# Multi-head cross-attention with low-rank-adapted query, key-value and output projections, eight batches

A Trainium2 kernel in raw Bass, and a series of changes to it. Each change is traced through the code, then its result is given.

Each engine runs its own hand-ordered program, and only semaphores order one engine against another. Sync moves data by DMA, the Tensor engine does the matrix products into PSUM banks, and the Scalar engine does the exponentials and many of the high parts of the split operands. The Vector engine does maxima, low parts and normalization, and Pool splits inputs, places maxima and builds stacked operands. Work is cut into slots: batch 0 runs slots up to 34, each middle batch runs 32 slots from slot 3, and the last batch mixes attention with folding the output weights and the first output products. Inside the slots, wait counts grow linearly with the batch number, while ring positions and banks do not depend on it.

## The inputs

The reference program's inputs, by name, type and shape:

~~~text
x: float32 [8, 256, 1024]
ctx_4096: float32 [8, 256, 1024]
L0_xattn_Wq: float32 [1024, 1024]
L0_xattn_Aq: float32 [1024, 16]
L0_xattn_Bq: float32 [16, 1024]
L0_xattn_Wk: float32 [1024, 256]
L0_xattn_Ak: float32 [1024, 16]
L0_xattn_Bk: float32 [16, 256]
L0_xattn_Wv: float32 [1024, 256]
L0_xattn_Av: float32 [1024, 16]
L0_xattn_Bv: float32 [16, 256]
L0_xattn_Wo: float32 [1024, 1024]
L0_xattn_Ao: float32 [1024, 16]
L0_xattn_Bo: float32 [16, 1024]
~~~

## The kernel

This version passes the check below. Parts that the changes do not touch are left out, as marked.

~~~python
from contextlib import ExitStack
import concourse.bass as bass
from concourse import mybir
P = 128
NB = 8
S = 256
D = 1024
KT = D // P
HD = 32
NG = 8
GH = 4
KV = NG * HD
R = 4
LORA_SCALE = 2.0
SCORE_SCALE = float(HD) ** -0.5
SLOTS = 4 * NG
AHEAD = 4
RING = 4
M_ROWS = 8
TURN = 1
LORA_O_SLOTS = (18, 19, 20, 22, 23, 24, 26, 27, 28)
SPLIT_SLOTS = ((3, 7, 8, 11), (3, 8, 12, 16))
LOW_SLOTS = (15, 16, 18, 19)
FIRST_SPLIT = (29, 30, 31, 32)
KM = 3 * HD + M_ROWS
FIRST = 3
GROUP_MM = 3 * KT
FILL = 9
DMA = 16
F32 = mybir.dt.float32
F32R = mybir.dt.float32r
ALU = mybir.AluOpType
ACT = mybir.ActivationFunctionType
AXIS = mybir.AxisListType.X
PROLOGUE = [("k", 0, 0), ("k", 1, 0), ("q", 0, 0), ("v", 0, 0), ("q", 1, 0), ("q", 2, 0),
            ("q", 3, 0), ("v", 1, 0)]
PRO_V = 3
PRO_Q = (2, 4, 5, 6)
BODY = [("q", 4, 0), ("q", 5, 0), ("q", 6, 0), ("q", 7, 0), ("k", 0, 1), ("k", 1, 1),
        ("q", 0, 1), ("q", 1, 1), ("q", 2, 1), ("q", 3, 1), ("v", 0, 1), ("v", 1, 1)]
LAST = [g for g in BODY if g[2] == 0]
PRO = len(PROLOGUE)
PER = len(BODY)
SPLITS_PER = sum(g[0] != "v" for g in BODY)
SPLITS_PRO = sum(g[0] != "v" for g in PROLOGUE)
assert PER * GROUP_MM == SLOTS * FILL
FOLD_KV, FOLD_Q, FOLD_O = 0, KT, 3 * KT
FOLDS = 5 * KT
WARM_UP = 32
FOLD_SLOTS = (4, 5, 8, 9, 12, 13, 16, 17) + tuple(range(20, 28))
LAST_FILL = 6
OUT_SLOT = 18
OUT_STEPS = (2, 2, 5, 5, 5, 5, 5, 5, 5, 5, 4, 6, 6, 6, 6, 6, 6, 6, 6)
assert sum(OUT_STEPS) == 4 * GROUP_MM
OUT_ROWS = (24, 29, 33, 37)
EARLY, EARLY_FILL = 6, 7
PRODUCTS = (("A11", "B11", 0), ("S4", "B22", 1), ("S2", "T2", 6), ("A12", "B21", 7), ("S3", "T3", 2),
            ("S1", "T1", 3), ("A22", "T4", 4))
P1, P3, P6, P2, P7, P5, P4 = range(7)
ADDED = ("S1", "S2", "S4", "S3")
T1_SLOTS = (30, 30, 31, 31, 33, 33, 34, 34, 35, 36, 36, 37)
WEAVE = (((),) + ((("v", 3),),) * 3 + ((("q", 3),),) * 3 + ((("q", 6),),)
         + ((("q", 9),), (("v", 9),), (("v", 6), ("n", 3)), (("n", 9),), (("n", 9),), (("n", 9),), (("n", 9),), (("n", 9),)))
W_RING = 10
KV_ROWS, Q_ROWS = 96, 80
SUM_RING = 4
def xattn(nc, xt, ct, xn, wq, wkv, wo, akv, bkv, aq, bq, a4o, b4o, out):
    with ExitStack() as ctx:
        def sb(name, shape, dt):
            return ctx.enter_context(nc.sbuf_tensor(name, shape, dt))
        def sem(name):
            return ctx.enter_context(nc.semaphore(name))
        w_hl = [sb("w_hi", [P, KT, D], F32R), sb("w_lo", [P, KT, D], F32R)]
        wkv_both = sb("wkv_both", [P, 2, KT, 2 * KV], F32R)
        x_both = sb("x_both", [P, 2, KT, S], F32R)
        c_both = sb("c_both", [P, 2, KT, S], F32R)
# ... lines 77 to 102 left out
        w_raw_o = [stage[:, 512 * i:512 * (i + 1)] for i in range(4)] + [raw[:, i, :] for i in range(4)]
        def rows_of(tile, rows):
            return tile[0:rows].rearrange("p a b -> p (a b)")
        stack_a = [rows_of(q_stack[:, 0], KV_ROWS), rows_of(q_stack[:, 2], Q_ROWS)]
# ... lines 107 to 115 left out
        added_room = dict(zip(ADDED, [t[:].rearrange("p a b -> p (a b)") for t in (v_new, v_sb, ctx_stage, scales)]))
        wo_forms = {"B11": [t[:, 0:4, :] for t in wkv_hl], "B21": [t[:, 4:8, :] for t in wkv_hl],
                    "B12": [t[:, 0:4, 512:1024] for t in w_hl], "B22": [t[:, 4:8, 512:1024] for t in w_hl],
                    "T1": [t[:].rearrange("p (a b) n -> p a (b n)", b=2) for t in c_hl],
                    "T2": [t[:, 0:4, 512:1024] for t in w_hl],
                    "T3": [w_hl[1][:, 4 * i:4 * i + 4, 0:512] for i in range(2)],
                    "T4": [t[:].rearrange("p (a b) n -> p a (b n)", b=2) for t in x_hl]}
        t3_raw = w_sum
        t1_raw, t2_raw = (probs_t[:, i].rearrange("p a b n -> p (a b n)").rearrange("p (a n) -> p a n", a=4)
                          for i in range(2))
        t4_raw = t1_raw
        u2, u3 = (t2_raw[:, i, :] for i in range(2))
        x_rows = [stage[:, D * i:D * (i + 1)] for i in range(2)]
        out_rows = [raw[:, 2 * i:2 * i + 2, :].rearrange("p a b -> p (a b)") for i in range(2)]
        banks = ctx.enter_context(nc.psum_tensor("banks", [P, 8, 512], F32))
        score_banks = [banks[:, i, :] for i in (0, 1, 5)]
        st_bank = [banks[:, 2 + i, :] for i in range(2)]
        ctx_bank = banks[:, 4, 0:S]
        proj_bank = [banks[:, 6 + i, :] for i in range(2)]
        q_dram = nc.dram_tensor("q_parts", [4, 2, P, S], F32, kind="Internal").ap()
        k_dram = nc.dram_tensor("k_parts", [2, 2, P, S], F32, kind="Internal").ap()
        r_dram = nc.dram_tensor("r_rows", [2, GH, S], F32, kind="Internal").ap()
        ctx_dram = nc.dram_tensor("context", [NB, NG, P, S], F32, kind="Internal").ap()
# ... lines 139 to 207 left out
        def score_bank(s):
            return score_banks[s % SLOTS % 30 % 3]
        def bank_freed(s):
            i = s % SLOTS
            return s - (2 if i < 2 else 5 if i == 2 else 3) + 1
        def split_number(i, n):
            return n * SPLITS_PER + (SPLITS_PRO + sum(g[0] != "v" for g in BODY[:i]))
        def end_slot(i, last=False):
            return FIRST + (GROUP_MM * (i + 1) - 1) // (LAST_FILL if last else FILL)
        def fold_tile(f):
            base = FOLD_Q if f < FOLD_O else FOLD_O
            return (f - base) % KT, (f - base) // KT
        def w_raw_of(f):
            return w_raw[f % W_RING] if f < FOLD_O else w_raw_o[f % 4 + 4 * (f >= FOLD_O + KT)]
        def lora_o_ready(engine):
            engine.wait_ge(lora_ready, 2)
            engine.wait_ge(lora_b_ready, 4)
        def w_landed(f):
            if f < FOLD_O:
                return w_in[f % W_RING], DMA * (f // W_RING + 1)
            return wo_in[f % 4], DMA * ((f - FOLD_O) // 4 + 1)
        def pe_adds(f):
            return f < FOLD_Q or f in (FOLD_Q + 1, FOLD_Q + 3, FOLD_Q + 5, FOLD_Q + 7, FOLD_Q + 8, FOLD_Q + 12)
        def sums_to(f):
            return sum(not pe_adds(i) for i in range(f + 1))
        def adds_to(f):
            return sum(pe_adds(i) for i in range(f + 1))
        def sum_of(f):
            return w_sum[:, (sums_to(f) - 1) % SUM_RING, :]
        def lows_done(engine, f):
            engine.wait_ge(w_lo_dve, adds_to(f))
            if sums_to(f):
                engine.wait_ge(w_lo_pool, sums_to(f))
        def fold_bank(f):
            return banks[:, f % 4, :] if f < FOLD_O else proj_bank[f - FOLD_O not in (2, 3, 6, 7)]
        def w_piece(f, part):
            if f < FOLD_Q:
                return wkv_hl[part][:, f, :]
# ... lines 246 to 248 left out
            return w_hl[part][:, kt, 512 * half:512 * (half + 1)]
        def wo_piece(part, kt, half):
            return w_hl[part][:, kt, 512:1024] if half else wkv_hl[part][:, kt, :]
        def fold_chunks(s):
            return [FOLD_O + FOLD_SLOTS.index(s)] if s in FOLD_SLOTS else []
        def out_group(s):
            i = s - OUT_SLOT
            return range(sum(OUT_STEPS[:i]), sum(OUT_STEPS[:i + 1])) if 0 <= i < len(OUT_STEPS) else ()
        def first_out_bank(j):
            return proj_bank[j == 2]
        def out_bank(n):
            return banks[:, 2 + n, :]
        def product_bank(p):
            return banks[:, PRODUCTS[p][2], :]
        def products_to(v, p):
            return 7 * (v - 2) + p + 1
        def quarter(raw_tile, name):
            i, j = int(name[1]) - 1, int(name[2]) - 1
            return raw_tile.rearrange("p a (h n) -> p a h n", h=2)[:, 2 * j:2 * j + 2, :, P * i:P * (i + 1)]
# ... lines 268 to 272 left out
        def added(name):
            return added_room[name].rearrange("p (a h n) -> p a h n", a=2, h=2)
        def form(p, part):
            return form_room[p][:, 512 * part:512 * (part + 1)].rearrange("p (a h n) -> p a h n", a=2, h=2)
        def row_quarter(rows, i, l):
            return rows[i - 1][:, 512 * (l - 1):512 * l]
        def need(engine, semaphore, value):
            if not isinstance(value, int) or value > 0:
                engine.wait_ge(semaphore, value)
        @block.sync
        def _(sp):
            def wait(semaphore, value):
                sp.wait_ge(semaphore, value)
                if not isinstance(value, int):
                    sp.sem_inc(sp_waits, 1)
            def load_inputs(src, b, j):
                sp.dma_start(raw[:, j, :], src[b, :, 2 * S * j:2 * S * (j + 1)]).then_inc(raw_in[j], DMA)
# ... lines 290 to 361 left out
            def send_early(g):
                send_q(g, PRO_Q[g] + 1)
# ... lines 364 to 396 left out
                def put_rows(g):
                    wait(turned_out, unit0 + (g + 2))
                    sp.dma_start(r_dram[g % 2], turned_sb[KM:KM + GH, (g + 1) % 2]).then_inc(r_stored[g % 2], DMA)
# ... lines 400 to 473 left out
                def late_loads(*chunks):
                    for i in chunks:
                        load_w(FOLD_O + i)
# ... lines 477 to 536 left out
            def store_first(h):
                wait(o_out, 3 + h)
                sp.dma_start(out[0, P * h:P * (h + 1), :], x_rows[h]).then_inc(out_stored[h], DMA)
            def load_rows(v, h):
                sp.dma_start(x_rows[h], xn[v, P * h:P * (h + 1), :]).then_inc(rows_in[h], DMA)
# ... lines 542 to 562 left out
            for n, (h, half) in enumerate(((0, 0), (1, 1), (0, 1), (1, 0))):
                cols = slice(512 * half, 512 * (half + 1))
                wait(o_out, 4 * (NB - 1) + n + 1)
                sp.dma_start(out[NB - 1, P * h:P * (h + 1), cols], out_rows[h][:, cols]).then_inc(out_stored[h], DMA)
            for h in range(2):
                wait(out_stored[h], DMA * (NB + 2))
        @block.gpsimd
        def _(pool):
            for i, (tile, value) in enumerate(((ident, 1.0), (half_ident, 0.5))):
                nc.gpsimd.memset(tile[:], 0.0).then_inc(ident_zero, 1)
                pool.wait_ge(ident_zero, i + 1)
                nc.gpsimd.affine_select(out=tile[:], in_=tile[:], compare_op=ALU.not_equal, fill=value,
                                        base=0, pattern=[[-1, P]],
                                        channel_multiplier=1).then_inc(ident_ready, 1)
            def w_low(f):
                pool.wait_ge(w_hi_done, f + 1)
                nc.gpsimd.tensor_tensor(w_piece(f, 1), sum_of(f), w_piece(f, 0),
                                        ALU.subtract).then_inc(w_lo_pool, 1)
            def stack_lows(n):
                rows = slice(32, KV_ROWS - 32) if n == 0 else slice(32, 48)
                b_rows = slice(64, KV_ROWS) if n == 0 else slice(64, Q_ROWS)
                pool.wait_ge(stack_hi_act, 2 * n + 1)
                nc.gpsimd.tensor_tensor(stack_b[n][b_rows], b_raw[n][b_rows], stack_b[n][b_rows],
                                        ALU.subtract).then_inc(stack_lo_pool, 1)
                pool.wait_ge(stack_lo_pool, 2 * n + 1)
                pool.wait_ge(stack_hi_act, 2 * n + 2)
                nc.gpsimd.tensor_tensor(stack_a[n][rows, 512:], a_raw[n][1][rows], stack_a[n][rows, 512:],
                                        ALU.subtract).then_inc(stack_lo_pool, 1)
                pool.wait_ge(stack_lo_pool, 2 * n + 2)
            nc.gpsimd.memset(max_parts[:], 0.0).then_inc(consts_ready, 1)
            nc.gpsimd.memset(ones[:], 1.0).then_inc(consts_ready, 1)
            nc.gpsimd.memset(head_mask[:], 0.0).then_inc(consts_zero, 1)
            for i in range(2):
                pool.wait_ge(consts_zero, i + 1)
                nc.gpsimd.affine_select(out=head_mask[:], in_=head_mask[:], compare_op=ALU.not_equal,
                                        fill=1.0, base=-(3 * HD + GH * i), pattern=[[-1, GH]],
                                        channel_multiplier=1).then_inc(consts_ready if i else consts_zero, 1)
            pool.wait_ge(consts_ready, 3)
            nc.gpsimd.memset(k_stack[3 * HD:KM].bitcast(F32), -1.0).then_inc(consts_ready, 1)
            pool.wait_ge(consts_ready, 4)
            stack_lows(0)
            stack_lows(1)
            for f in range(FOLD_Q, FOLD_O):
                if not pe_adds(f):
                    w_low(f)
            pool.wait_ge(w_lo_pool, sums_to(FOLD_O - 1))
            def input_high(parts, j, fills, hi_done, hi_count):
                hi = parts[0][:, 2 * j:2 * j + 2, :].rearrange("p a b -> p (a b)")
                pool.wait_ge(raw_in[j], fills * DMA)
                nc.gpsimd.tensor_tensor(hi, raw[:, j, :], ones[:, 0:1].broadcast_to([P, 2 * S]),
                                        ALU.mult).then_inc(hi_done, 1)
                pool.wait_ge(hi_done, hi_count)
            def next_high(b, j):
                input_high(x_hl, j, b * 2 + 4, x_hi_done, b * 4 + (j + 5))
            def input_split(parts, j, fills, hi_done, hi_count, ready):
                cols = [t[:, 2 * j:2 * j + 2, :].rearrange("p a b -> p (a b)") for t in parts]
                input_high(parts, j, fills, hi_done, hi_count)
                nc.gpsimd.tensor_tensor(cols[1], raw[:, j, :], cols[0], ALU.subtract).then_inc(ready, 1)
                pool.wait_ge(ready, hi_count)
            def build_stack_o(step):
                o_a, o_b, a_dst, b_dst = stage[:, 0:D], stage[:, D:2 * D], *lora_o
                if step == 0:
                    pool.wait_ge(lora_in[2], DMA * 2)
                if step < 3:
                    raw_part, part, i = ((o_b, b_dst, step), (o_b, b_dst, step), (o_a, a_dst, 0))[step]
                    cols = slice(512 * i, 512 * (i + 1))
                    nc.gpsimd.tensor_tensor(part[:, cols], raw_part[:, cols], ones[:, 0:1].broadcast_to([P, 2 * S]),
                                            ALU.mult).then_inc(lora_o_part, 1)
                    pool.wait_ge(lora_o_part, step + 1)
                    if step == 2:
                        pool.wait_ge(lora_hi_act, 1)
                else:
                    kind, i = divmod(step - 3, 2)
                    rows = (slice(32, 64), slice(96, 128), slice(64, 128))[kind]
                    raw_part, part = (o_b, b_dst) if kind < 2 else (o_a, a_dst)
                    cols = slice(512 * i, 512 * (i + 1))
                    nc.gpsimd.tensor_tensor(part[rows, cols], raw_part[rows, cols], part[rows, cols], ALU.subtract
                                            ).then_inc(lora_b_ready if kind < 2 else lora_ready, 1)
                    pool.wait_ge(*((lora_b_ready, step - 2) if kind < 2 else (lora_ready, step - 6)))
            def place_max(b, u, hp):
                rows, heads = slice(3 * HD, KM), slice(2 * hp, 2 * hp + 2)
                if hp == 0:
                    pool.wait_ge(turned_out, b * NG + (u + 1))
                nc.gpsimd.tensor_tensor(q_stack[rows, u % RING, heads],
                                        turned_sb[rows, u % 2].unsqueeze(1).broadcast_to([M_ROWS, 2, S]),
                                        head_mask[rows, heads].unsqueeze(2).broadcast_to([M_ROWS, 2, S]),
                                        ALU.mult).then_inc(max_placed, 1)
                pool.wait_ge(max_placed, b * (2 * NG) + (2 * u + hp + 1))
            def slot(b, s, first, last):
                u, c = divmod(s, 4)
                if s == 14 and not last:
                    pool.wait_ge(proj_mm, b * PER + (PRO + BODY.index(("q", 7, 0)) + 1))
                    next_high(b, 0)
                if c == TURN and u >= 0 and not (last and u >= NG):
                    for hp in range(2):
                        place_max(b, u, hp)
                if last:
                    for f in fold_chunks(s - 1):
                        w_low(f)
                        pool.wait_ge(w_lo_pool, sums_to(f))
                if s in SPLIT_SLOTS[last]:
                    j = SPLIT_SLOTS[last].index(s)
                    if j == 0:
                        pool.wait_ge(proj_mm, b * PER + PRO)
                    input_split(c_hl, j, b * 2 + 3, c_hi_done, b * 4 + (j + 5), c_ready)
                if s == 5:
                    pool.wait_ge(proj_out, b * PER + PRO)
                    need(pool, ctx_mm, b * NG)
                    nc.gpsimd.tensor_tensor(v_sb[:], v_new[:], ones[:, 0:2].unsqueeze(2).broadcast_to([P, 2, KV]), ALU.mult).then_inc(v_moved, 1)
                    pool.wait_ge(v_moved, b + 1)
                if 14 < s < 18 and not last:
                    next_high(b, s - 14)
                if first and s in LORA_O_SLOTS:
                    build_stack_o(LORA_O_SLOTS.index(s))
            for s in range(FIRST + SLOTS):
                slot(0, s, True, False)
            for b in range(1, NB - 1):
                for s in range(FIRST, FIRST + SLOTS):
                    slot(b, s, False, False)
            for s in range(FIRST, SLOTS + 2):
                slot(NB - 1, s, False, True)
            def add_forms(v):
                def a(name):
                    return quarter(ctx_raw[v % 2], name)
                pool.wait_ge(ctx_in[v % 2], (v + 1) // 2 * 2 * DMA)
                pool.wait_ge(form_lo, products_to(v - 1, P5))
                for n, (name, one, two, op) in enumerate((
                        ("S1", a("A21"), a("A22"), ALU.add), ("S2", added("S1"), a("A11"), ALU.subtract),
                        ("S4", a("A12"), added("S2"), ALU.subtract), ("S3", a("A11"), a("A21"), ALU.subtract))):
                    nc.gpsimd.tensor_tensor(added(name), one, two, op).then_inc(form_added, 1)
                    pool.wait_ge(form_added, 4 * (v - 2) + n + 1)
            def add_rows(v):
                def add(i, l, what):
                    x = row_quarter(x_rows, i, l)
                    nc.gpsimd.tensor_tensor(x, x, what, ALU.add).then_inc(rows_added, 1)
                pool.wait_ge(copied, v - 1)
                pool.wait_ge(rows_in[0], (v + 1) * DMA)
# ... lines 700 to 713 left out
        def _(act):
            def high(parts, j, done, fills):
                act.wait_ge(raw_in[j], fills * DMA)
                nc.scalar.activation(parts[0][:, 2 * j:2 * j + 2, :].rearrange("p a b -> p (a b)"),
                                     raw[:, j, :], ACT.Copy).then_inc(done, 1)
            def w_high(f):
                if pe_adds(f):
                    act.wait_ge(fold_mm, f + 1)
                    nc.scalar.activation(w_piece(f, 0), fold_bank(f), ACT.Copy,
                                         scale=LORA_SCALE).then_inc(w_hi_done, 1)
                else:
                    act.wait_ge(w_summed, sums_to(f))
                    nc.scalar.activation(w_piece(f, 0), sum_of(f), ACT.Copy).then_inc(w_hi_done, 1)
            def proj_high(kind, i, bank, group_id, stored):
                act.wait_ge(proj_mm, group_id + 1)
                if kind == "q":
                    if stored is not None:
# ... lines 731 to 757 left out
            def build_stack(n):
                act.wait_ge(lora_in[n], DMA * 3)
                nc.scalar.activation(stack_b[n], b_raw[n], ACT.Copy).then_inc(stack_hi_act, 1)
                nc.scalar.activation(stack_a[n][:, 512:], a_raw[n][1], ACT.Copy).then_inc(stack_hi_act, 1)
            def build_stack_o():
                act.wait_ge(lora_in[2], DMA * 2)
                nc.scalar.activation(lora_o[0][:, 512:], stage[:, 512:D], ACT.Copy).then_inc(lora_hi_act, 1)
            def w_highs(*folds):
                for f in folds:
                    w_high(FOLD_Q + f)
            def early_q_high(g):
                proj_high("q", g, PRO_Q[g] % 2, PRO_Q[g], DMA if g >= 2 else None)
# ... lines 770 to 786 left out
            def proj_highs(b, s, last):
                for i, (kind, gi, nxt) in enumerate(LAST if last else BODY):
                    if end_slot(i, last) + 1 == s and kind != "v":
                        fills = b * 4 + (4 * nxt + gi // 2) if kind == "q" else b + 1
                        proj_high(kind, gi, i % 2, b * PER + (PRO + i), fills * DMA)
            def slot(b, s, first, last):
                u, c = divmod(s, 4)
                if last:
                    proj_highs(b, s, last)
                if not (first and u < 1) and not (last and u > NG):
                    exp_turned(b, u - 1, c)
                if not last and (s > FIRST or s == FIRST and not first):
                    proj_highs(b, s, last)
                if s + AHEAD > 0 and not (last and s + AHEAD - 1 >= SLOTS):
                    exps(b, s + AHEAD - 1)
                if first and s == 0:
                    proj_high("q", 3, EARLY % 2, EARLY, DMA)
                if first and s == 6:
                    build_stack_o()
                if last:
                    for f in fold_chunks(s):
                        if f >= FOLD_O + KT:
                            w_high(f)
                    if s in FIRST_SPLIT:
                        j = FIRST_SPLIT.index(s)
                        act.wait_ge(ctx_in[1], 2 * DMA)
                        nc.scalar.activation(o_parts[1][0][:, 2 * j:2 * j + 2, :].rearrange("p a b -> p (a b)"),
                                             ctx_raw[1][:, j, :], ACT.Copy).then_inc(first_hi, 1)
            for s in range(-AHEAD, FIRST + SLOTS):
                slot(0, s, True, False)
            for b in range(1, NB - 1):
                for s in range(FIRST, FIRST + SLOTS):
                    slot(b, s, False, False)
            for s in range(FIRST, SLOTS + 4):
                slot(NB - 1, s, False, True)
            def t_high(name, raw_tile, steps):
                act.wait_ge(t_step, steps)
                nc.scalar.activation(wo_forms[name][0], raw_tile, ACT.Copy).then_inc(t_hi, 1)
            def form_high(v, p):
                if v > 2:
                    act.wait_ge(product_mm, products_to(v - 1, p))
                name = PRODUCTS[p][0]
                if name[0] == "A":
                    act.wait_ge(ctx_in[v % 2], (v + 1) // 2 * 2 * DMA)
                else:
                    act.wait_ge(form_added, 4 * (v - 2) + ADDED.index(name) + 1)
                nc.scalar.activation(form(p, 0), form_source(v, p), ACT.Copy).then_inc(form_hi, 1)
            def copy_first(v):
                act.wait_ge(product_mm, products_to(v, P1))
                need(act, rows_added, 4 * (v - 3) + 1)
                need(act, u_done, 2 * (v - 3) + 1)
                nc.scalar.activation(p1_copy[:], product_bank(P1), ACT.Copy).then_inc(copied, 1)
            act.wait_ge(st_mm, NB * SLOTS)
            form_high(2, P1)
            act.wait_ge(o_mm, 4)
            t_high("T1", t1_raw, 12)
            t_high("T3", t3_raw[:], 14)
            form_high(2, P3)
            form_high(2, P6)
            form_high(2, P2)
            act.wait_ge(o_mm, 6)
            t_high("T2", t2_raw, 15)
            form_high(2, P7)
            form_high(2, P5)
            for i in range(2):
                act.wait_ge(q_stored[i], NB * 4 * DMA)
            form_high(2, P4)
            act.wait_ge(o_mm, 8)
            t_high("T4", t4_raw, 17)
            for v in range(2, NB):
# ... lines 857 to 861 left out
        @block.vector
        def _(dve):
            def build_stack(n):
                rows = slice(32, KV_ROWS - 32) if n == 0 else slice(32, 48)
                dve.wait_ge(lora_in[n], DMA * 3)
                nc.vector.tensor_copy(stack_a[n][:, 0:512], a_raw[n][0]).then_inc(stack_hi_dve, 1)
                dve.wait_ge(stack_hi_dve, n + 1)
                nc.vector.tensor_tensor(stack_a[n][rows, 0:512], a_raw[n][0][rows], stack_a[n][rows, 0:512],
                                        ALU.subtract).then_inc(stack_lo_dve, 1)
            def w_total(f):
                dve.wait_ge(fold_mm, f + 1)
                dve.wait_ge(*w_landed(f))
                if sums_to(f) > SUM_RING:
                    dve.wait_ge(w_lo_pool, sums_to(f) - SUM_RING)
                nc.vector.scalar_tensor_tensor(
                    out=sum_of(f), in0=fold_bank(f), scalar=LORA_SCALE, in1=w_raw_of(f),
                    op0=ALU.mult, op1=ALU.add).then_inc(w_summed, 1)
            def wo_high(f):
                nc.vector.scalar_tensor_tensor(
                    out=w_piece(f, 0), in0=fold_bank(f), scalar=LORA_SCALE, in1=w_raw_of(f),
                    op0=ALU.mult, op1=ALU.add).then_inc(w_hi_done, 1)
            def w_low(f):
                dve.wait_ge(w_hi_done, f + 1)
                nc.vector.scalar_tensor_tensor(
                    out=w_piece(f, 1), in0=fold_bank(f), scalar=LORA_SCALE, in1=w_piece(f, 0),
                    op0=ALU.mult, op1=ALU.subtract).then_inc(w_lo_dve, 1)
            def narrow_low(kind, i, bank, group_id, splits, moves):
                src = proj_bank[bank][:, 0:S]
                if kind == "v":
                    dve.wait_ge(proj_mm, group_id + 1)
                    need(dve, v_moved, moves)
                    nc.vector.tensor_copy(v_new[:, i, :], src).then_inc(proj_out, 1)
                elif kind == "k":
                    dve.wait_ge(proj_hi, splits)
                    nc.vector.scalar_tensor_tensor(
                        out=k_stage[:, i, 1, :], in0=src, scalar=-SCORE_SCALE, in1=k_stage[:, i, 0, :],
                        op0=ALU.mult, op1=ALU.subtract).then_inc(proj_out, 1)
                else:
                    dve.wait_ge(proj_hi, splits)
                    nc.vector.tensor_tensor(q_stage[:, i % 2, 1, :], src, q_stage[:, i % 2, 0, :],
                                            ALU.subtract).then_inc(proj_out, 1)
            def proj_low(kind, i, bank, group_id, splits, moves):
                main, minor = (proj_bank[bank][:, S * n:S * (n + 1)] for n in range(2))
# ... lines 905 to 910 left out
                elif kind == "k":
                    hi, lo = (k_stage[:, i, n, :] for n in range(2))
                    dve.wait_ge(proj_hi, splits)
                    nc.vector.scalar_tensor_tensor(out=lo, in0=main, scalar=-SCORE_SCALE, in1=hi,
                                                   op0=ALU.mult, op1=ALU.subtract).then_inc(proj_part, 1)
                    dve.wait_ge(proj_part, group_id + 1)
                    nc.vector.scalar_tensor_tensor(out=lo, in0=minor, scalar=-SCORE_SCALE, in1=lo,
                                                   op0=ALU.mult, op1=ALU.add).then_inc(proj_out, 1)
                else:
                    hi, lo = (q_stage[:, i % 2, n, :] for n in range(2))
                    dve.wait_ge(proj_hi, splits)
                    nc.vector.tensor_tensor(lo, main, hi, ALU.subtract).then_inc(proj_part, 1)
                    dve.wait_ge(proj_part, group_id + 1)
                    nc.vector.tensor_tensor(lo, minor, lo, ALU.add).then_inc(proj_out, 1)
# ... lines 925 to 930 left out
            def split_max(b, u):
# ... lines 932 to 935 left out
                dve.wait_ge(max_hi, b * NG + (u + 1))
                nc.vector.tensor_tensor(lo, both, hi, ALU.subtract).then_inc(max_split, 1)
                dve.wait_ge(max_split, b * NG + (u + 1))
            def turn_max(b, u):
# ... lines 940 to 951 left out
            def normalize(b, u):
# ... lines 953 to 955 left out
                nc.vector.tensor_tensor(ctx_stage[:, u % 2, :], ctx_bank, scales[:, u % 2, :],
                                        ALU.mult).then_inc(ctx_done, 1)
            def input_low(parts, j, hi_done, ready, count):
                cols = [t[:, 2 * j:2 * j + 2, :].rearrange("p a b -> p (a b)") for t in parts]
                dve.wait_ge(hi_done, count)
                nc.vector.tensor_tensor(cols[1], raw[:, j, :], cols[0], ALU.subtract).then_inc(ready, 1)
            def w_pairs(*pairs):
                for f in pairs:
                    if not pe_adds(f):
                        w_total(f)
                    w_total(f + 1)
                    if pe_adds(f):
                        w_low(f)
            def early_q_low(g):
                narrow_low("q", g, PRO_Q[g] % 2, PRO_Q[g], 3 + g, None)
            dve.sem_inc(proj_part, PRO)
            build_stack(0)
            for f in range(FOLD_Q):
                w_low(f)
                if 2 <= f < 6:
                    input_low(c_hl, f - 2, c_hi_done, c_ready, f - 1)
            build_stack(1)
            narrow_low("k", 0, 0, 0, 1, None)
            def x_low(j):
                input_low(x_hl, j, x_hi_done, x_ready, j + 1)
            x_low(0)
            x_low(1)
            narrow_low("k", 1, 1, 1, 2, None)
            w_total(FOLD_Q)
            w_total(FOLD_Q + 2)
# ... lines 986 to 1003 left out
            def proj_lows(b, s, last):
                for i, (kind, gi, nxt) in enumerate(LAST if last else BODY):
                    if end_slot(i, last) + 1 == s:
                        (narrow_low if last else proj_low)(
                                 kind, gi, i % 2, b * PER + (PRO + i),
                                 split_number(i + 1, b) if kind != "v" and not last else
                                 b * SPLITS_PER + (SPLITS_PRO + i + 1),
                                 b + 1)
# ... lines 1012 to 1018 left out
            def first_low(j):
                hi, lo = (t[:, 2 * j:2 * j + 2, :].rearrange("p a b -> p (a b)") for t in o_parts[1])
                dve.wait_ge(first_hi, j + 1)
                nc.vector.tensor_tensor(lo, ctx_raw[1][:, j, :], hi, ALU.subtract).then_inc(o_ready, 1)
            def t1_piece(n):
                op, kt = divmod(n, 4)
                if op == 0:
                    if kt == 0:
                        dve.wait_ge(w_lo_pool, sums_to(FOLDS - 1))
                    nc.vector.tensor_tensor(t3_raw[:, kt, :], wo_forms["B12"][0][:, kt, :].bitcast(F32),
                                            wo_forms["B12"][1][:, kt, :].bitcast(F32), ALU.add).then_inc(t_step, 1)
# ... lines 1030 to 1035 left out
                else:
                    dve.wait_ge(t_step, n - 3)
                    nc.vector.tensor_tensor(t1_raw[:, kt, :], t1_raw[:, kt, :],
                                            wo_forms["B11"][1][:, kt, :].bitcast(F32), ALU.subtract).then_inc(t_step, 1)
            def t_sum(place, one, two, how, steps):
                dve.wait_ge(t_step, steps)
                nc.vector.tensor_tensor(place, one, two, how).then_inc(t_step, 1)
            def add_form(name, one, two, how):
                nc.vector.tensor_tensor(added(name), one, two, how).then_inc(form_added, 1)
            def t_low(name, raw_tile, highs):
                dve.wait_ge(t_hi, highs)
                nc.vector.tensor_tensor(wo_forms[name][1], raw_tile, wo_forms[name][0], ALU.subtract).then_inc(t_lo, 1)
            def form_low(v, p):
                dve.wait_ge(form_hi, products_to(v, p))
                nc.vector.tensor_tensor(form(p, 1), form_source(v, p), form(p, 0), ALU.subtract).then_inc(form_lo, 1)
            def slot(b, s, first, last):
                u, c = divmod(s, 4)
                if last:
                    if s in OUT_ROWS:
                        first_rows(OUT_ROWS.index(s))
                if s + AHEAD > 0 and not (last and s + AHEAD - 1 >= SLOTS):
                    row_max(b, s + AHEAD - 1)
                if last:
                    proj_lows(b, s, last)
                here = u >= 0 and not (last and u >= NG)
                if c == 0 and here:
                    split_max(b, u)
                if c == 0 and u >= 0 and not (last and u > NG):
                    turn_max(b, u)
                if last:
                    for f in fold_chunks(s):
                        w_total(f)
                        if f < FOLD_O + KT:
                            wo_high(f)
                if c == 3 and here:
                    reciprocal(b, u)
                if c == 3 and not (first and u < 2):
                    normalize(b, u - 2)
                if last:
                    if s - 1 in FIRST_SPLIT:
                        first_low(FIRST_SPLIT.index(s - 1))
                    for n in range(len(T1_SLOTS)):
                        if T1_SLOTS[n] == s:
                            t1_piece(n)
                if first and s == 1:
                    narrow_low("q", 3, EARLY % 2, EARLY, 6, None)
                if s < FIRST:
                    return
                if s == FIRST:
                    (narrow_low if first else proj_low)("v", 1, 1, b * PER + (PRO - 1), None, b)
                if not last:
                    proj_lows(b, s, last)
                    if s in LOW_SLOTS:
                        j = LOW_SLOTS.index(s)
                        input_low(x_hl, j, x_hi_done, x_ready, b * 4 + (j + 5))
            for s in range(-AHEAD, FIRST + SLOTS):
                slot(0, s, True, False)
            for b in range(1, NB - 1):
                for s in range(FIRST, FIRST + SLOTS):
                    slot(b, s, False, False)
            for s in range(FIRST, SLOTS + 8):
                slot(NB - 1, s, False, True)
            for h in range(2):
                dve.sem_inc(out_stored[h], DMA)
            def plain_rows(n):
                half, h = 1 - n // 2, n % 2
                if half == 1:
# ... lines 1103 to 1174 left out
        def _(pe):
# ... lines 1176 to 1229 left out
            def inputs_ready(kind, i, k, batches):
                if i == 0 and kind in "qk" and k % 6 == 0:
                    pe.wait_ge(x_ready if kind == "q" else c_ready, batches * 4 + (k // 6 + 1))
# ... lines 1233 to 1270 left out
            def out_step(i, bank, qh, half, k):
                kt, product = divmod(k, 3)
                w_part, t_part = ((0, 0), (0, 1), (1, 0))[product]
                mm = nc.tensor.matmul(
                    bank, o_parts[i][t_part][:, kt, P * qh:P * (qh + 1)],
                    wo_piece(w_part, kt, half),
                    start=(k == 0), stop=(k == GROUP_MM - 1))
                if k == GROUP_MM - 1:
                    mm.then_inc(o_mm, 1)
# ... lines 1280 to 1315 left out
            def slot(b, s, first, last):
                u, c = divmod(s, 4)
                if last:
                    for f in fold_chunks(s):
                        if f == FOLD_O:
                            lora_o_ready(pe)
                        if f - FOLD_O in (0, 2, 4, 6, 8):
                            pe.wait_ge(proj_out, b * PER + (PRO + (f - FOLD_O) // 2))
                        fold_mms(f)
                if not (first and u < 1) and not (last and u > NG):
                    scores_t(b, u - 1, c)
                if s < FIRST:
                    lo = EARLY_FILL * (s + AHEAD)
                    groups, todo = PROLOGUE[EARLY:], range(lo, lo + EARLY_FILL)
                else:
                    fill = LAST_FILL if last else FILL
                    lo = fill * (s - FIRST)
                    groups, todo = LAST if last else BODY, range(lo, lo + fill)
                for k in todo:
                    j, step = divmod(k, GROUP_MM)
                    if j >= len(groups):
                        break
                    kind, i, nx = groups[j]
                    if step == 0:
                        pe.wait_ge(proj_out, EARLY + j - 1 if s < FIRST else
                                   b * PER + (PRO + j - 1))
                        if last and j >= 1:
                            pe.wait_ge(w_hi_done, FOLD_O + 2 * j)
                    if first and s >= FIRST and k == 0:
                        lows_done(pe, FOLD_O - 1)
                    if nx:
                        inputs_ready(kind, i, step, b + 1)
                    (narrow_step if last or s < FIRST else group_step)(kind, i, j % 2, step)
                if c == 0 and not (first and u < 2):
                    context(b, u - 2)
                if not (last and s + AHEAD >= SLOTS):
                    scores(b, s + AHEAD)
                if last:
                    for step in out_group(s):
                        j, k = divmod(step, GROUP_MM)
                        half, qh = divmod(j, 2)
                        if step == 0:
                            pe.wait_ge(c_ready, 4 * NB + 4)
                            pe.wait_ge(w_hi_done, FOLD_O + KT)
                        if k == 0 and j == 1:
                            pe.wait_ge(o_out, 1)
                        if k == 0 and j == 2:
                            pe.wait_ge(w_summed, sums_to(FOLDS - 1))
                        if k == 0 and j == 3:
                            pe.wait_ge(o_out, 2)
                        if qh == 0 and k % 3 == 0:
                            lows_done(pe, FOLD_O + KT * half + k // 3)
                        out_step(0, first_out_bank(j), qh, half, k)
            for s in range(-AHEAD, FIRST + SLOTS):
                slot(0, s, True, False)
            for b in range(1, NB - 1):
                for s in range(FIRST, FIRST + SLOTS):
                    slot(b, s, False, False)
            for s in range(FIRST, SLOTS + 5):
                slot(NB - 1, s, False, True)
            pe.wait_ge(o_ready, 4)
            for n in range(4):
                if n == 2:
                    pe.wait_ge(ctx_done, NB * NG)
                for k in range(GROUP_MM):
# ... lines 1381 to 1403 left out
def kernel(**inputs):
# ... lines 1405 to 1407 left out
    def w(name):
        return np.asarray(inputs["L0_xattn_" + name])
    def by_columns(a):
        a = np.asarray(a).transpose(0, 2, 1).reshape(NB, KT, P, S)
        return a.transpose(0, 2, 1, 3).reshape(NB, P, KT * S)
    def stacked(a):
        t = np.zeros((R, P // R, a.shape[1]), a.dtype)
        t[:, :a.shape[0]] = a
        return t.reshape(P, a.shape[1])
# ... lines 1417 to 1443 left out
    args = [nc.dram_tensor(n, a.shape, mybir.dt.from_np(a.dtype), kind="ExternalInput").ap()
            for n, a in arrays.items()]
    out = nc.dram_tensor("out", (NB, S, D), F32, kind="ExternalOutput").ap()
# ... lines 1447 to 1450 left out
~~~

## The check

Each version is built for the chip and then run in the instruction-level simulator with its race detector on. The run must end, and the outputs must be finite and agree with the reference within bounds. A version can fail by a data race (a PSUM bank conflict among them), a semaphore race, a deadlock, NaN or inf, wrong values, a read of memory that it has not written, or a refusal by the build. The simulator fills memory that was never written with NaN and refuses most reads of bytes that still belong to an earlier tile.

## Change 1, to the kernel above

~~~diff
--- before.py
+++ after.py
@@ -18,7 +18,7 @@
 RING = 4
 M_ROWS = 8
 TURN = 1
-LORA_O_SLOTS = (18, 19, 20, 22, 23, 24, 26, 27, 28)
+LORA_O_SLOTS = (5, 8, 9, 12, 13, 20, 21, 24, 25, 28, 29, 33)
 SPLIT_SLOTS = ((3, 7, 8, 11), (3, 8, 12, 16))
 LOW_SLOTS = (15, 16, 18, 19)
 FIRST_SPLIT = (29, 30, 31, 32)
@@ -220,8 +220,8 @@
         def w_raw_of(f):
             return w_raw[f % W_RING] if f < FOLD_O else w_raw_o[f % 4 + 4 * (f >= FOLD_O + KT)]
         def lora_o_ready(engine):
-            engine.wait_ge(lora_ready, 2)
-            engine.wait_ge(lora_b_ready, 4)
+            engine.wait_ge(lora_ready, 1)
+            engine.wait_ge(lora_b_ready, 2)
         def w_landed(f):
             if f < FOLD_O:
                 return w_in[f % W_RING], DMA * (f // W_RING + 1)
@@ -619,26 +619,6 @@
                 input_high(parts, j, fills, hi_done, hi_count)
                 nc.gpsimd.tensor_tensor(cols[1], raw[:, j, :], cols[0], ALU.subtract).then_inc(ready, 1)
                 pool.wait_ge(ready, hi_count)
-            def build_stack_o(step):
-                o_a, o_b, a_dst, b_dst = stage[:, 0:D], stage[:, D:2 * D], *lora_o
-                if step == 0:
-                    pool.wait_ge(lora_in[2], DMA * 2)
-                if step < 3:
-                    raw_part, part, i = ((o_b, b_dst, step), (o_b, b_dst, step), (o_a, a_dst, 0))[step]
-                    cols = slice(512 * i, 512 * (i + 1))
-                    nc.gpsimd.tensor_tensor(part[:, cols], raw_part[:, cols], ones[:, 0:1].broadcast_to([P, 2 * S]),
-                                            ALU.mult).then_inc(lora_o_part, 1)
-                    pool.wait_ge(lora_o_part, step + 1)
-                    if step == 2:
-                        pool.wait_ge(lora_hi_act, 1)
-                else:
-                    kind, i = divmod(step - 3, 2)
-                    rows = (slice(32, 64), slice(96, 128), slice(64, 128))[kind]
-                    raw_part, part = (o_b, b_dst) if kind < 2 else (o_a, a_dst)
-                    cols = slice(512 * i, 512 * (i + 1))
-                    nc.gpsimd.tensor_tensor(part[rows, cols], raw_part[rows, cols], part[rows, cols], ALU.subtract
-                                            ).then_inc(lora_b_ready if kind < 2 else lora_ready, 1)
-                    pool.wait_ge(*((lora_b_ready, step - 2) if kind < 2 else (lora_ready, step - 6)))
             def place_max(b, u, hp):
                 rows, heads = slice(3 * HD, KM), slice(2 * hp, 2 * hp + 2)
                 if hp == 0:
@@ -672,11 +652,9 @@
                     pool.wait_ge(v_moved, b + 1)
                 if 14 < s < 18 and not last:
                     next_high(b, s - 14)
-                if first and s in LORA_O_SLOTS:
-                    build_stack_o(LORA_O_SLOTS.index(s))
             for s in range(FIRST + SLOTS):
                 slot(0, s, True, False)
-            for b in range(1, NB - 1):
+            with pool.Fori(1, NB - 1) as b:
                 for s in range(FIRST, FIRST + SLOTS):
                     slot(b, s, False, False)
             for s in range(FIRST, SLOTS + 2):
@@ -814,7 +792,7 @@
                                              ctx_raw[1][:, j, :], ACT.Copy).then_inc(first_hi, 1)
             for s in range(-AHEAD, FIRST + SLOTS):
                 slot(0, s, True, False)
-            for b in range(1, NB - 1):
+            with act.Fori(1, NB - 1) as b:
                 for s in range(FIRST, FIRST + SLOTS):
                     slot(b, s, False, False)
             for s in range(FIRST, SLOTS + 4):
@@ -868,6 +846,23 @@
                 dve.wait_ge(stack_hi_dve, n + 1)
                 nc.vector.tensor_tensor(stack_a[n][rows, 0:512], a_raw[n][0][rows], stack_a[n][rows, 0:512],
                                         ALU.subtract).then_inc(stack_lo_dve, 1)
+            def build_stack_o(step):
+                o_a, o_b, a_dst, b_dst = stage[:, 0:D], stage[:, D:2 * D], *lora_o
+                if step == 0:
+                    dve.wait_ge(lora_in[2], DMA * 2)
+                if step < 6:
+                    raw_part, part, i = ((o_b, b_dst, step) if step < 4 else (o_a, a_dst, step - 4))
+                    cols = slice(256 * i, 256 * (i + 1))
+                    nc.vector.tensor_copy(part[:, cols], raw_part[:, cols]).then_inc(lora_o_part, 1)
+                else:
+                    kind, i = divmod(step - 6, 2)
+                    rows = (slice(32, 64), slice(96, 128), slice(64, 128))[kind]
+                    raw_part, part = (o_b, b_dst) if kind < 2 else (o_a, a_dst)
+                    cols = slice(512 * i, 512 * (i + 1))
+                    dve.wait_ge(lora_o_part, 6)
+                    dve.wait_ge(lora_hi_act, 1)
+                    nc.vector.tensor_tensor(part[rows, cols], raw_part[rows, cols], part[rows, cols], ALU.subtract
+                                            ).then_inc((lora_ready if kind == 2 else lora_b_ready) if i else lora_o_part, 1)
             def w_total(f):
                 dve.wait_ge(fold_mm, f + 1)
                 dve.wait_ge(*w_landed(f))
@@ -1083,6 +1078,8 @@
                     return
                 if s == FIRST:
                     (narrow_low if first else proj_low)("v", 1, 1, b * PER + (PRO - 1), None, b)
+                if first and s in LORA_O_SLOTS:
+                    build_stack_o(LORA_O_SLOTS.index(s))
                 if not last:
                     proj_lows(b, s, last)
                     if s in LOW_SLOTS:
@@ -1090,7 +1087,7 @@
                         input_low(x_hl, j, x_hi_done, x_ready, b * 4 + (j + 5))
             for s in range(-AHEAD, FIRST + SLOTS):
                 slot(0, s, True, False)
-            for b in range(1, NB - 1):
+            with dve.Fori(1, NB - 1) as b:
                 for s in range(FIRST, FIRST + SLOTS):
                     slot(b, s, False, False)
             for s in range(FIRST, SLOTS + 8):
@@ -1368,7 +1365,7 @@
                         out_step(0, first_out_bank(j), qh, half, k)
             for s in range(-AHEAD, FIRST + SLOTS):
                 slot(0, s, True, False)
-            for b in range(1, NB - 1):
+            with pe.Fori(1, NB - 1) as b:
                 for s in range(FIRST, FIRST + SLOTS):
                     slot(b, s, False, False)
             for s in range(FIRST, SLOTS + 5):
~~~

The change moves build_stack_o from Pool to the Vector engine as twelve steps with new LORA_O_SLOTS, lowers both thresholds in lora_o_ready, and turns four engines' batch loops into Fori loops. Two things are to be checked: whether lora_ready at 1 and lora_b_ready at 2 imply that all twelve steps have finished, and whether slot is correct with b held in a register.

Steps 0 to 5 copy `o_b` and the first half of `o_a`, adding 6 to `lora_o_part`. Steps 6 to 11 subtract behind `dve.wait_ge(lora_o_part, 6)` and `dve.wait_ge(lora_hi_act, 1)`, raised by the Scalar engine in slot 6. Steps 7 and 9 add to `lora_b_ready`, step 11 to `lora_ready`. Steps 6, 8 and 10 are earlier on a queue that the Trainium skill's PSUM page calls strict FIFO, and between each pair `split_max` of slot 24, 28 or 32 waits on `max_split` for a later Vector instruction. The twelve slots, 5 to 33, lie within batch 0, so counts 2 and 1 cover all twelve steps.

`Fori(1, NB - 1)` runs b from 1 to 6, like `range`. Waits in `slot` are linear in b, and `need` waits on a register as on the unrolled `b * NG`, which is 8 or more. Branches test s, c, `first` and `last`. Indices are `u % RING`, `u % 2` and `i % 2`; 8 units and 12 groups per batch keep them independent of b.

Verdict: it passes the check.

Result: the version passed the check.

## Change 2, on top of change 1

~~~diff
--- before.py
+++ after.py
@@ -18,7 +18,7 @@
 RING = 4
 M_ROWS = 8
 TURN = 1
-LORA_O_SLOTS = (5, 8, 9, 12, 13, 20, 21, 24, 25, 28, 29, 33)
+LORA_O_SLOTS = (18, 19, 20, 22, 23, 24, 26, 27, 28)
 SPLIT_SLOTS = ((3, 7, 8, 11), (3, 8, 12, 16))
 LOW_SLOTS = (15, 16, 18, 19)
 FIRST_SPLIT = (29, 30, 31, 32)
@@ -64,6 +64,7 @@
 W_RING = 10
 KV_ROWS, Q_ROWS = 96, 80
 SUM_RING = 4
+PAIRED = NB * NG - NG - 2
 def xattn(nc, xt, ct, xn, wq, wkv, wo, akv, bkv, aq, bq, a4o, b4o, out):
     with ExitStack() as ctx:
         def sb(name, shape, dt):
@@ -122,7 +123,9 @@
                     "T4": [t[:].rearrange("p (a b) n -> p a (b n)", b=2) for t in x_hl]}
         t3_raw = w_sum
         t1_raw, t2_raw = (probs_t[:, i].rearrange("p a b n -> p (a b n)").rearrange("p (a n) -> p a n", a=4)
-                          for i in range(2))
+                          for i in (1, 0))
+        p_room = [probs_t[:, 0], probs_t[:, 1],
+                  w_sum[:].rearrange("p a b -> p (a b)").rearrange("p (t h n) -> p t h n", t=2, h=GH)]
         t4_raw = t1_raw
         u2, u3 = (t2_raw[:, i, :] for i in range(2))
         x_rows = [stage[:, D * i:D * (i + 1)] for i in range(2)]
~~~

The change sets LORA_O_SLOTS to a tuple of nine slots, exchanges the halves of probs_t behind t1_raw and t2_raw, and adds PAIRED and p_room. Two things are to be checked: whether t1_piece writes t1_raw only after the last context read of that half of probs_t, and whether the build_stack_o steps issued bring lora_b_ready and lora_ready to the values lora_o_ready awaits.

`t1_raw` now names `probs_t[:, 1]`. In the last batch pieces 4 to 7 of `t1_piece` fill it in slots 33 and 34. `normalize` of slot 35 reads the only `ctx_bank`, which `context` of slot 36 refills for unit 7, so the pieces precede that context. The version it starts from gives them `probs_t[:, 0]`, so unit 7 lies in `probs_t[:, 1]`, now overwritten before its read. This second fault needs slot 33.

`LORA_O_SLOTS.index(s)` yields only steps 0 to 8. Step 7 adds 1 to `lora_b_ready`; its second increment is step 9's, and the only one of `lora_ready` is step 11's. `lora_o_ready` awaits 2 and 1.

In slot 4 of the last batch the Tensor engine stops at `lora_o_ready(pe)`, before `fold_mms(f)` with f = 24. The Vector engine's `w_total(f)` needs that fold, Pool's `w_low(f)` needs the `wo_high(f)` queued behind it, and the Scalar engine needs `scores_t`, which follows the stop. Batch 0's steps are spent, so nothing adds to `lora_ready`, and slot 33 of the last batch is never reached.

Verdict: it deadlocks.

Result: the version deadlocked.

~~~text
DeadlockException: Deadlock detected!
simulate(): machine quiescent with 6 timeline(s) still parked — deadlock:
  The program has branches, so an instruction said to be still to come may never run.
  Core 0: SP is stuck at I-1137 (EventSemaphore, just before kernel.py:307): lora_ready (Sem148) is 0 and must be >= 1. Nothing found on this core adds to it.
  Core 0: PE is stuck at I-5862 (EventSemaphore, just before kernel.py:1196): lora_ready (Sem148) is 0 and must be >= 1. Nothing found on this core adds to it.
  Core 0: ACT is stuck at I-2551 (EventSemaphore, just before kernel.py:736): st_mm (Sem171) is 224 and must be >= 225. PE I-5866 (Matmult, kernel.py:1254) would add 1, but comes 3 instructions after I-5862, where PE is stuck; 31 more instructions would add to it.
[cut]
~~~

## Change 3, to the kernel above

~~~diff
--- before.py
+++ after.py
@@ -64,6 +64,7 @@
 W_RING = 10
 KV_ROWS, Q_ROWS = 96, 80
 SUM_RING = 4
+PAIRED = NB * NG - NG - 2
 def xattn(nc, xt, ct, xn, wq, wkv, wo, akv, bkv, aq, bq, a4o, b4o, out):
     with ExitStack() as ctx:
         def sb(name, shape, dt):
@@ -122,7 +123,9 @@
                     "T4": [t[:].rearrange("p (a b) n -> p a (b n)", b=2) for t in x_hl]}
         t3_raw = w_sum
         t1_raw, t2_raw = (probs_t[:, i].rearrange("p a b n -> p (a b n)").rearrange("p (a n) -> p a n", a=4)
-                          for i in range(2))
+                          for i in (1, 0))
+        p_room = [probs_t[:, 0], probs_t[:, 1],
+                  w_sum[:].rearrange("p a b -> p (a b)").rearrange("p (t h n) -> p t h n", t=2, h=GH)]
         t4_raw = t1_raw
         u2, u3 = (t2_raw[:, i, :] for i in range(2))
         x_rows = [stage[:, D * i:D * (i + 1)] for i in range(2)]
~~~

The change exchanges the halves of probs_t that t1_raw and t2_raw name, and with them t4_raw, u2 and u3, and adds the names PAIRED and p_room. Two things are to be checked: whether the half of probs_t under t2_raw is free when T2, u2 and u3 are written, and whether t1_piece writes t1_raw only after context has finished reading that half.

`t_high("T2", t2_raw, 15)` awaits fifteen `t_step` counts, and `t1_piece` supplies the first twelve, ending in slot 37 of the last batch. T2, and later u2 and u3, are written after `normalize` of slot 35 has consumed unit 6's context, so unit 6's half is free.

`context` of slot 36 refills the only `ctx_bank` for unit 7, so it must follow that `normalize`. Pieces 4 to 7 precede both, in slots 33 and 34 of the Vector engine's FIFO queue, and write the four rows of `t1_raw` that pieces 8 to 11 update in place. The kernel above gives them `probs_t[:, 0]`; unit 7 therefore occupies `probs_t[:, 1]`, which is now `t1_raw`.

The Scalar engine fills that half by `exp_turned` in slots 32 to 35. In slot 33 `first_low` awaits `first_hi` 4, raised in slot 32, which puts only c = 0 before the pieces. The fills for c = 1 to 3 and the pieces write the same columns of `probs_t` unordered; either order destroys T1 or unit 7's probabilities.

Verdict: it fails with a data race.

Result: the version failed with a data race.

~~~text
RaceCondition: Single-core race (core 0)
WRITE(probs_t) without proper synchronization with prior op WRITE(probs_t) which is DVE instruction #1051, but this WRITE is only synchronized with DVE instructions through #1039.
Prior Instruction I-6439 : DVE TensorTensor wait:S[t_step]>=2 out=[dt.float32@probs_t_set+2560:[[4096, 128], [1, 512]]] in=[dt.float32@w_sum_set+512:[[2048, 128], [1, 512]], dt.float32@wkv_both_set+512:[[8192, 128], [1, 512]]] op=AluOpType.subtract  update:S[t_step]++1
Current Instruction I-3938 : ACT Activation wait:S[st_mm]>=254 out=[dt.float32@probs_t_set+2560:[[4096, 128], [1, 512]]] in=[dt.float32@banks_set+1536:[[4096, 128], [1, 512]], 0, -1, 0] func=ActivationFunctionType.Exp  update:S[st_exp]++1
~~~

## Change 4, to the kernel above

~~~diff
--- before.py
+++ after.py
@@ -676,7 +676,7 @@
                     build_stack_o(LORA_O_SLOTS.index(s))
             for s in range(FIRST + SLOTS):
                 slot(0, s, True, False)
-            for b in range(1, NB - 1):
+            with pool.Fori(1, NB - 1) as b:
                 for s in range(FIRST, FIRST + SLOTS):
                     slot(b, s, False, False)
             for s in range(FIRST, SLOTS + 2):
@@ -814,7 +814,7 @@
                                              ctx_raw[1][:, j, :], ACT.Copy).then_inc(first_hi, 1)
             for s in range(-AHEAD, FIRST + SLOTS):
                 slot(0, s, True, False)
-            for b in range(1, NB - 1):
+            with act.Fori(1, NB - 1) as b:
                 for s in range(FIRST, FIRST + SLOTS):
                     slot(b, s, False, False)
             for s in range(FIRST, SLOTS + 4):
@@ -1090,7 +1090,7 @@
                         input_low(x_hl, j, x_hi_done, x_ready, b * 4 + (j + 5))
             for s in range(-AHEAD, FIRST + SLOTS):
                 slot(0, s, True, False)
-            for b in range(1, NB - 1):
+            with dve.Fori(1, NB - 1) as b:
                 for s in range(FIRST, FIRST + SLOTS):
                     slot(b, s, False, False)
             for s in range(FIRST, SLOTS + 8):
@@ -1368,7 +1368,7 @@
                         out_step(0, first_out_bank(j), qh, half, k)
             for s in range(-AHEAD, FIRST + SLOTS):
                 slot(0, s, True, False)
-            for b in range(1, NB - 1):
+            with pe.Fori(1, NB - 1) as b:
                 for s in range(FIRST, FIRST + SLOTS):
                     slot(b, s, False, False)
             for s in range(FIRST, SLOTS + 5):
~~~

The change replaces the unrolled Python loop over the middle batches with a Fori loop on the Pool, Scalar, Vector and Tensor engines, leaving the loop bodies as they were. Two things are to be checked: whether every wait value that slot and need form from the register b equals the unrolled one, and whether no buffer, bank or branch choice in slot depends on b being a Python integer.

`Fori(1, NB - 1)` gives six trips, b = 1 to 6, the values of the unrolled loop. In Pool's `slot` the wait on `proj_mm` in slot 14 is `b * PER + (PRO + BODY.index(("q", 7, 0)) + 1)`, which is 12b + 12. The Tensor engine's wait on `proj_out` is 12b + 8 + j - 1, and `split_number` is 10b plus a constant. Each value is b times a constant plus a constant, so every trip awaits the unrolled number. `need` always waits on a register; the unrolled `b * NG` is 8 to 48, positive, and waited too.

Branches in `slot` test s, c, u, `first` and `last`; in the loop both flags are False, and u and c come from `divmod(s, 4)`. Ring positions are `u % RING` and `u % 2`, and NG = 8 is a multiple of 4 and 2, so they repeat every batch. Projection banks use `i % 2` with PER = 12, and `score_bank` uses `s % SLOTS`. No choice in the printed lines reads b, so each trip issues the unrolled instructions.

Verdict: it passes the check.

Result: the version passed the check.
